# Image-patch tokenizer, token mixer, cross-image bus and MLP with spike counts

A Trainium2 kernel in raw Bass, and a series of changes to it. Each change is traced through the code, then its result is given.

The kernel handles 16 images of 36 tokens in two groups of 10 and 6 images, cut into three token tiles of 120 and two of 108. TensorE multiplies tokenizer and MLP operands as high and low parts. ScalarE rounds the high parts and applies activations, GpSimd forms many of the low parts and the `pow` steps, and VectorE does normalisation, softmax and residual arithmetic. Each engine runs its own straight-line program, and named semaphores count finished steps, so that `t + 1` means tiles 0 to `t` are done. Eight PSUM banks are reused in turn by fixed tables such as `X_BANKS`, `O_AT` and `YT_BANKS`. Dummy matmuls on `warm`, issued by `keep_warm`, keep TensorE busy.

## The inputs

The reference program's inputs, by name, type and shape:

~~~text
x: float32 [16, 3, 96, 96]
L0_tok_W1: float32 [768, 256]
L0_tok_b1: float32 [256]
L0_tok_W2: float32 [256, 256]
L0_tok_b2: float32 [256]
L0_attn_w_norm_in: float32 [256]
L0_attn_w_norm_out: float32 [256]
L0_attn_router_w1: float32 [256, 128]
L0_attn_router_w2: float32 [128, 3]
L0_attn_router_b2: float32 [3]
L0_attn_ttt_w1: float32 [256, 64]
L0_attn_ttt_b1: float32 [64]
L0_attn_ttt_w2: float32 [64, 32]
L0_attn_ttt_b2: float32 [32]
L0_attn_lambdas: float32 [8]
L0_attn_slr_wq1: float32 [256, 32]
L0_attn_slr_wq2: float32 [256, 32]
L0_attn_slr_wk1: float32 [256, 32]
L0_attn_slr_wk2: float32 [256, 32]
L0_attn_slr_wv: float32 [256, 32]
L0_attn_slr_wo: float32 [32, 256]
L0_attn_slr_lam: float32 []
L0_attn_landmarks: float32 [64, 256]
L0_attn_mix_w: float32 [512, 256]
L0_attn_bus_compress: float32 [256, 128]
L0_attn_bus_expand: float32 [128, 256]
L0_attn_bus_publish: float32 [128, 128]
L0_ffn_W_fc: float32 [1024, 256]
L0_ffn_W_proj: float32 [256, 1024]
~~~

## The kernel

This version passes the check below. Parts that the changes do not touch are left out, as marked.

~~~python
from contextlib import ExitStack
import numpy as np
import concourse.bass as bass
from concourse import mybir
ALU = mybir.AluOpType
ACT = mybir.ActivationFunctionType
F32 = mybir.dt.float32
F32R = mybir.dt.float32r
AX = mybir.AxisListType
P = 128
D = 256
DF = D // P
B = 16
GRID = 6
S = GRID * GRID
T = B * S
PATCH = 16
KP = 3 * PATCH * PATCH // P
DH = 32
SLOTS = 64
BUS = 128
F = 1024
MF = F // P
PAIR = 2 * S
NPAIR = B // 2
HALF = 64
HEADS = 8
EPS_LN = 1e-5
EPS_RMS = 1.1920929e-07
BETA, THRESHOLD, NUM_STEPS = 0.9, 1.0, 5
G_IMAGES = (10, 6)
G_TILES = (3, 2)
G_FIRST = (0, G_IMAGES[0])
G_TOKENS = tuple(n * S for n in G_IMAGES)
G_AT = (0, G_TOKENS[0])
NG = len(G_IMAGES)
NB = max(G_IMAGES)
NT = sum(G_TILES)
GT = max(G_TOKENS)
TILES = [(g, G_AT[g] + j * (G_TOKENS[g] // G_TILES[g]), G_TOKENS[g] // G_TILES[g])
         for g in range(NG) for j in range(G_TILES[g])]
TILES_OF = [[t for t, tile in enumerate(TILES) if tile[0] == g] for g in range(NG)]
PAIRS_OF = [range(G_FIRST[g] // 2, (G_FIRST[g] + G_IMAGES[g]) // 2) for g in range(NG)]
NBUF = 3
FILL = (8, 4, 2, 2)
WARM = 10
WC = 512
W2_AT, B2_AT = 0, DF * D
PACK_A = B2_AT + D
VEC = 3 * DF + 3 + 1
QK_AT = 0
V_AT = QK_AT + DF * P
R1_AT = V_AT + DF * DH
LW_AT = R1_AT + DF * P
R2_AT = LW_AT + DF * (SLOTS + DH)
WO_AT = R2_AT + 3
PACK_B = WO_AT + D
BUS_AT = 2 * DF * D
PACK_C = BUS_AT + D + BUS + D
PACK_F = DF * F
PACK_P = MF * D
def group_span(g):
    return slice(G_AT[g], G_AT[g] + G_TOKENS[g])
# ... lines 64 to 83 left out
def build(nc, v_d, pw0_d, pw1_d, a_d, b_d, c_d, f_d, p_d, out_d):
    thresholds = spike_thresholds()
    ctx = ExitStack()
    with ctx:
        def sb(name, shape, dtype=F32):
            return ctx.enter_context(nc.sbuf_tensor(name, shape, dtype))
        def sem(name):
            return ctx.enter_context(nc.semaphore(name))
        W0 = D + G_TOKENS[0]
        PW = KP * (D + T)
# ... lines 94 to 96 left out
        def w1_of(x, k, m):
            return x[:, k * W0 + m * P:k * W0 + (m + 1) * P]
        def patches_of(x, k, g):
            at = k * W0 + D if g == 0 else KP * W0 + k * G_TOKENS[1]
            return x[:, at:at + G_TOKENS[g]]
# ... lines 102 to 152 left out
        Q_AT = [G_AT[g] + g * (HALF - S) for g in range(NG)]
# ... lines 154 to 202 left out
        bank = [ctx.enter_context(nc.psum_tensor(f"bank{i}", [P, 512], F32)) for i in range(8)]
        def ps_z(g, m):
            return bank[2 * g + m][:, 0:G_TOKENS[g]]
        XT_BANKS = [6, 0, 6, 2, 2]
        def ps_h(t):
            return bank[4 + t % 2][:, 0:D]
        def ps_xt(t, f):
            return bank[XT_BANKS[t] + f][:, 0:P]
# ... lines 211 to 215 left out
        def ps_s(g, i):
            n = len(PAIRS_OF[g])
            return bank[6 + i][:, 0:n * S].rearrange("p (j k) -> p j k", j=n)
# ... lines 219 to 223 left out
        PT = [[(0, PAIRS_OF[0][0:3]), (1, PAIRS_OF[0][3:])], [(1, PAIRS_OF[1])]]
        def ps_pt(b, n):
            return bank[b][0:PAIR, 0:n * P].rearrange("p (j q) -> p j q", j=n)
        def ps_c(g):
            return bank[(7, 4)[g]][SLOTS:SLOTS + DH, 0:G_TOKENS[g]]
        O_AT = [(2, 0), (2, D), (3, 0), (6, 0), (6, D)]
        X_BANKS = [2, 0, 3, 6, 7]
        YT_BANKS = [1, 4, 7, 1, 4]
        FC_BANKS = [0, 2, 3]
        Y_BANKS = [6, 7, 1, 4, 5]
        def ps_o(t):
            b_, at = O_AT[t]
            return bank[b_][:, at:at + D]
        def ps_x(t):
            return bank[X_BANKS[t]][:, 0:D]
        def ps_m(g, f):
            return bank[5][:, f * NB:f * NB + G_IMAGES[g]]
        def ps_row(g):
            return bank[5][0:G_IMAGES[g], D:2 * D]
        def ps_yt(t):
            return bank[YT_BANKS[t]][:, 0:D].rearrange("p (f n) -> p f n", f=DF)
        def ps_f(i):
            return bank[FC_BANKS[i % len(FC_BANKS)]][:, 0:G_TOKENS[i // MF]]
        def ps_y(t):
            return bank[Y_BANKS[t]][:, 0:D]
# ... lines 249 to 266 left out
        def by_pool(n):
            return n - n // 3
        block = ctx.enter_context(nc.Block())
        @block.sync
        def _(sp_):
            for k in range(KP):
                sp_.dma_start(pw[:, k * W0:(k + 1) * W0], pw0_d[:, k * W0:(k + 1) * W0]).then_inc(pw0_in[k], 16)
            n = K1 * G_TOKENS[1]
            for h in range(2):
                sp_.dma_start(pw[:, G1 + h * n:G1 + (h + 1) * n], pw1_d[:, h * n:(h + 1) * n]).then_inc(pw1_in[h], 16)
                if h == 0:
                    sp_.dma_start(wa[:, :], a_d).then_inc(s["a_in"], 16)
            sp_.dma_start(wb[:, :], b_d).then_inc(s["b_in"], 16)
            sp_.dma_start(wc[:, :], c_d).then_inc(s["c_in"], 16)
            sp_.wait_ge(s["w1lo_ready"], KP)
            sp_.wait_ge(s["pwlo_ready"], KP + 2)
            sp_.dma_start(wf[:, :], f_d).then_inc(s["f_in"], 16)
            sp_.dma_start(wp[:, :], p_d).then_inc(s["p_in"], 16)
            for t, (_, t0, n) in enumerate(TILES):
                sp_.wait_ge(s["result_ready"], t + 1)
                sp_.dma_start(out_d[t0:t0 + n, :], result[0:n, t, :]).then_inc(s["out_sem"], 16)
            sp_.wait_ge(s["out_sem"], 16 * NT)
        @block.gpsimd
        def _(pool):
            g_ = nc.gpsimd
            g_.memset(warm[:, :], 0.5).then_inc(s["warm_ready"], 1)
            g_.memset(loaded[:, :], 0.0).then_inc(s["warm_ready"], 1)
            for k in range(KP):
                pool.wait_ge(s["pwhi_ready"], k + 1)
                g_.tensor_tensor(pw_lo[:, k * W0:k * W0 + D], pw[:, k * W0:k * W0 + D],
                                 pw_hi[:, k * W0:k * W0 + D].bitcast(F32), ALU.subtract).then_inc(s["w1lo_ready"], 1)
            g_.memset(ident[:, :], 0.0).then_inc(s["const_zero"], 1)
            g_.memset(image_sum[:, :, :], 1.0).then_inc(s["const_zero"], 1)
            g_.memset(image_row[:, :], 1.0).then_inc(s["const_zero"], 1)
            g_.memset(minus_half[:, :], -0.5).then_inc(s["const_ready"], 1)
            g_.memset(var_scale[:, 0:1], 1.0).then_inc(s["const_ready"], 1)
            g_.memset(var_scale[:, 1:2], 1.0 + EPS_RMS).then_inc(s["const_ready"], 1)
            g_.memset(var_shift[:, 0:1], EPS_LN).then_inc(s["const_ready"], 1)
            g_.memset(var_shift[:, 1:2], EPS_RMS * EPS_LN).then_inc(s["const_ready"], 1)
            pool.wait_ge(s["const_zero"], 3)
            g_.affine_select(out=ident[:, :], in_=ident[:, :], compare_op=ALU.not_equal, fill=1.0,
                             base=0, pattern=[[-1, P]], channel_multiplier=1).then_inc(s["const_ready"], 1)
            for g in range(NG):
                t_, n_ = TILES_OF[g][0], TILES[TILES_OF[g][0]][2]
                part = image_sum[:, t_:t_ + G_TILES[g], :]
                g_.affine_select(out=part, in_=part, compare_op=ALU.is_ge, fill=0.0, base=G_AT[g],
# ... lines 313 to 330 left out
            def ln_power(t):
                n = TILES[t][2]
                pool.wait_ge(s["ve_ready"], t + 1)
                g_.tensor_tensor(rs[0:n, t, :], ve[0:n, t, :], minus_half[0:n, :], ALU.pow).then_inc(s["rs_ready"], 1)
            def rms_power(t):
                n = TILES[t][2]
                pool.wait_ge(s["rve_ready"], t + 1)
                g_.tensor_tensor(rr[0:n, t:t + 1], rve[0:n, t:t + 1], minus_half[0:n, 0:1],
                                 ALU.pow).then_inc(s["rr_ready"], 1)
            def add_residual(t):
                n = TILES[t][2]
                pool.wait_ge(s["out2_ready"], t + 1)
                g_.tensor_tensor(h1p[0:n, t, :], out2[0:n, t, :], h0[0:n, t, :], ALU.add).then_inc(s["h1p_ready"], 1)
            def ln2_power(t):
                n = TILES[t][2]
                pool.wait_ge(s["ve2_ready"], t + 1)
                g_.tensor_tensor(rs2[0:n, t:t + 1], ve2[0:n, t:t + 1], minus_half[0:n, 0:1],
                                 ALU.pow).then_inc(s["rs2_ready"], 1)
            def low_part(w, hi, lo, c, hi_ready, lo_ready):
                pool.wait_ge(hi_ready, c + 1)
                at = slice(c * WC, (c + 1) * WC)
                g_.tensor_tensor(lo[:, at], w[:, at], hi[:, at].bitcast(F32), ALU.subtract).then_inc(lo_ready, 1)
            def wf_low(c):
                low_part(wf, wf_hi, wf_lo, c, s["wfhi_ready"], s["wflo_ready"])
            def wp_low(c):
                low_part(wp, wp_hi, wp_lo, c, s["wphi_ready"], s["wplo_ready"])
# ... lines 357 to 369 left out
            for f in range(DF):
                g_.memset(lam_scan[:, f, :].rearrange("p (b s) -> p b s", s=S)[:, :, 0:1],
                          0.0).then_inc(s["lam_ready"], 1)
            g_.tensor_scalar(one_minus_lam[:, :], lam, -1.0, 1.0, ALU.mult, ALU.add).then_inc(s["lam_ready"], 1)
            for t in TILES_OF[1]:
                ln_power(t)
            pool.wait_ge(s["b_in"], 16)
# ... lines 377 to 379 left out
            pool.wait_ge(s["lam_ready"], 2 * DF + 1)
            for f in range(DF):
                g_.tensor_scalar(mix_ssm[:, f, :], mix[:, f, :], one_minus_lam[:, f:f + 1], None,
                                 ALU.mult).then_inc(s["mixs_ready"], 1)
            for c in range(DF * F // WC):
                wf_low(c)
            for t in TILES_OF[0]:
                rms_power(t)
            for t in TILES_OF[0]:
                add_residual(t)
            for c in range(3):
                wp_low(c)
            rms_power(3)
            rms_power(4)
            ln2_power(0)
            ln2_power(1)
            ln2_power(2)
            wp_low(3)
            add_residual(3)
            add_residual(4)
            for t in TILES_OF[1]:
                ln2_power(t)
            for i in range(NG * MF):
                if i % 3 != 2:
                    hid_low(i)
        @block.scalar
        def _(act):
            e = nc.scalar
            act.dma_start(vec[:, :], v_d).then_inc(s["v_in"], 16)
            act.wait_ge(s["warm_ready"], 2)
            e.activation(loaded[:, 0:1], loaded[:, 1:2], ACT.Silu)
            for k in range(KP):
                act.wait_ge(pw0_in[k], 16)
                e.activation(pw_hi[:, k * W0:(k + 1) * W0], pw[:, k * W0:(k + 1) * W0],
                             ACT.Copy).then_inc(s["pwhi_ready"], 1)
            n1 = K1 * G_TOKENS[1]
            for h in range(2):
                act.wait_ge(pw1_in[h], 16)
                e.activation(pw_hi[:, G1 + h * n1:G1 + (h + 1) * n1], pw[:, G1 + h * n1:G1 + (h + 1) * n1],
                             ACT.Copy).then_inc(s["pwhi_ready"], 1)
            def silu(g):
                for m in range(DF):
                    act.wait_ge(s["z_ready"], g * DF + m + 1)
                    e.activation(hidden[:, m, group_span(g)], ps_z(g, m), ACT.Silu,
                                 bias=b1[:, m:m + 1]).then_inc(s["hidden_ready"], 1)
            def normed(t):
                n = TILES[t][2]
                act.wait_ge(s["nm_ready"], t + 1)
                e.activation(xhat[0:n, t, :], h0[0:n, t, :], ACT.Identity, bias=nm[0:n, t, 1:2],
                             scale=rs[0:n, t, 1:2]).then_inc(s["xhat_ready"], 1)
            def layernorm(t):
                n = TILES[t][2]
                e.activation(a[0:n, t, :], h0[0:n, t, :], ACT.Identity, bias=nm[0:n, t, 0:1],
                             scale=rs[0:n, t, 0:1]).then_inc(s["a_ready"], 1)
            def take_xt(t):
                _, t0, n = TILES[t]
                act.wait_ge(s["xt_ready"], t + 1)
                e.activation(xT[:, 0, t0:t0 + n], ps_xt(t, 0)[:, 0:n], ACT.Copy,
                             scale=w_in[:, 0:1]).then_inc(s["xt_act"], 1)
            def take_q(g):
                act.wait_ge(s["qk_ready"], g + 1)
                e.activation(qs[:, Q_AT[g]:Q_AT[g] + G_TOKENS[g]], ps_qk[g][0:2 * DH, :], ACT.Copy,
                             scale=float(DH) ** -0.5).then_inc(s["q_taken"], 1)
            def take_v(g):
                act.wait_ge(s["v_ready"], g + 1)
                j0, n = PAIRS_OF[g][0], len(PAIRS_OF[g])
                e.activation(vs[:, j0:j0 + n, :].rearrange("p j d -> p (j d)"), ps_v[g],
                             ACT.Copy).then_inc(s["v_taken"], 1)
            def router_hidden():
                act.wait_ge(s["r_ready"], 1)
                e.activation(rexp[:, :], ps_hid, ACT.Exp, scale=-1.0 / S).then_inc(s["rexp_ready"], 1)
            def exps(g):
                j0, n = PAIRS_OF[g][0], len(PAIRS_OF[g])
                act.wait_ge(s["sh_ready"], g + 1)
                e.activation(se[:, :, j0:j0 + n, :], sh[:, :, j0:j0 + n, :], ACT.Exp).then_inc(s["se_ready"], 1)
            def exp_router():
                act.wait_ge(s["lg_shift"], 1)
                e.activation(lge[:, :, :], lgd[:, :, :], ACT.Exp).then_inc(s["lg_exp"], 1)
            def exp_arc():
                act.wait_ge(s["arcb_ready"], 1)
                e.activation(arc_e[:, :], ps_arc, ACT.Exp, bias=arc_b[:, :],
                             scale=float(D) ** -0.5, accum_out=arc_s[:, :]).then_inc(s["arce_ready"], 1)
            def take_probs(n_, g, part):
                act.wait_ge(s["pt_ready"], n_ + 1)
                b_, js = PT[g][part]
                e.activation(probs_t[:, js[0]:js[0] + len(js), :].rearrange("k j (i q) -> k j i q", i=2),
                             ps_pt(b_, len(js)).rearrange("k j (i q) -> k j i q", i=2)[:, :, :, 0:S],
                             ACT.Copy).then_inc(s["pt_taken"], 1)
            def squares(t):
                n = TILES[t][2]
                act.wait_ge(s["o_ready"], [1, 1, 2, 3, 3][t])
                if t >= 1:
                    act.wait_ge(s["ssq_ready"], t)
                e.activation(sqj[0:n, :], ps_o(t)[0:n, :], ACT.Square, scale=float(D) ** -0.5,
                             accum_out=ssq[0:n, t:t + 1]).then_inc(s["ssq_ready"], 1)
            def take_row(g):
                nb = G_IMAGES[g]
                act.wait_ge(s["row_ready"], g + 1)
                e.activation(row[0:nb, g, :], ps_row(g), ACT.Copy).then_inc(s["row_taken"], 1)
            def f_high(t):
                _, t0, n = TILES[t]
                act.wait_ge(s["yt_ready"], t + 1)
                e.activation(f_hi[:, :, t0:t0 + n], ps_yt(t)[:, :, 0:n], ACT.Copy).then_inc(s["fhi_ready"], 1)
            def high_part(w, hi, c, ready):
                at = slice(c * WC, (c + 1) * WC)
                e.activation(hi[:, at], w[:, at], ACT.Copy).then_inc(ready, 1)
            def relu_of(i):
                g = i // MF
                act.wait_ge(s["fc_ready"], i + 1)
                if i >= NBUF:
                    act.wait_ge(s["square_ready"], i - NBUF + 1)
                e.activation(relu[:, i % NBUF, 0:G_TOKENS[g]], ps_f(i), ACT.Relu).then_inc(s["relu_ready"], 1)
            def hid_high(i):
                g, m = divmod(i, MF)
                act.wait_ge(s["relu_ready"], i + 1)
                e.activation(hid_hi[:, m, group_span(g)], relu[:, i % NBUF, 0:G_TOKENS[g]],
                             ACT.Square).then_inc(s["hidhi_ready"], 1)
            act.wait_ge(s["v_in"], 16)
            silu(0)
            normed(0)
# ... lines 500 to 511 left out
            exps(0)
            act.wait_ge(s["lw_ready"], 1)
            e.activation(lmwo_mix[:, :], ps_lw, ACT.Copy).then_inc(s["lw_taken"], 1)
            act.wait_ge(s["pe_ready"], 1)
            e.activation(pub_exp[:, :], ps_pe, ACT.Copy).then_inc(s["pe_taken"], 1)
            take_q(1)
            take_v(1)
            act.wait_ge(s["bus_ready"], 1)
            e.activation(bus_w[:, :, :], ps_bus, ACT.Copy).then_inc(s["bus_taken"], 1)
            act.wait_ge(s["f_in"], 16)
            high_part(wf, wf_hi, 0, s["wfhi_ready"])
            take_probs(0, 0, 0)
# ... lines 524 to 531 left out
            high_part(wf, wf_hi, 3, s["wfhi_ready"])
            act.wait_ge(s["p_in"], 16)
            layernorm(1)
            layernorm(2)
            for t in TILES_OF[0]:
                squares(t)
            take_probs(2, 1, 0)
            layernorm(3)
            layernorm(4)
            for c in range(MF * D // WC):
                high_part(wp, wp_hi, c, s["wphi_ready"])
            take_row(0)
            squares(3)
            squares(4)
            f_high(0)
            f_high(1)
            f_high(2)
            relu_of(0)
            take_row(1)
            hid_high(0)
            for i in range(1, NG * MF):
                relu_of(i)
                hid_high(i)
                if i == 3:
                    f_high(3)
                    f_high(4)
        @block.tensor
        def _(pe):
            mm = nc.tensor.matmul
            def mm_split(out, left, right, start, stop):
                mm(out, left[0], right[1], start=start, stop=False)
                mm(out, left[1], right[0], start=False, stop=False)
                return mm(out, left[0], right[0], start=False, stop=stop)
            def keep_warm(b_, n):
                for _ in range(n):
                    mm(bank[b_][:, :], warm[:, 0:P], warm[:, :], start=True, stop=True)
            def tokenizer_up(g, ks):
                for k in ks:
                    if g == 0:
                        pe.wait_ge(s["pwhi_ready"], k + 1)
                        pe.wait_ge(s["w1lo_ready"], k + 1)
                        pe.wait_ge(s["pwlo_ready"], k + 1)
                    elif k % K1 == 0:
                        pe.wait_ge(s["pwhi_ready"], KP + k // K1 + 1)
                        pe.wait_ge(s["pwlo_ready"], KP + k // K1 + 1)
                    for m in range(DF):
                        last = mm_split(ps_z(g, m), (w1_of(pw_hi, k, m), w1_of(pw_lo, k, m)),
                                        (patches_of(pw_hi, k, g), patches_of(pw_lo, k, g)),
                                        start=(k == 0), stop=(k == KP - 1))
                        if k == KP - 1:
                            last.then_inc(s["z_ready"], 1)
# ... lines 583 to 591 left out
            def transposes(out, in_, n):
                for f in range(DF):
                    last = nc.tensor.transpose(out(f)[:, 0:n], in_[0:n, f * P:(f + 1) * P], ident[0:n, 0:n])
                return last
# ... lines 596 to 603 left out
            def queries_keys(g):
                pe.wait_ge(s["xt_act"], TILES_OF[g][-1] + 1)
                pe.wait_ge(s["xt_dve"], TILES_OF[g][-1] + 1)
                if g >= 1:
                    pe.wait_ge(s["q_taken"], g)
# ... lines 609 to 634 left out
            def router_up():
                pe.wait_ge(s["route_ready"], 1)
                for k in range(DF):
                    last = mm(ps_hid, rw1[:, k, :], route[:, k, :], start=(k == 0), stop=(k == DF - 1))
                last.then_inc(s["r_ready"], 1)
# ... lines 640 to 645 left out
            def arc_logits():
                for k in range(DF):
                    last = mm(ps_arc, xT[:, k, S - 1:T:S], lmwo[:, k, 0:SLOTS],
                              start=(k == 0), stop=(k == DF - 1))
                last.then_inc(s["arc_ready"], 1)
            def arc_transpose():
                pe.wait_ge(s["arcp_ready"], 1)
                nc.tensor.transpose(ps_arct, arc_p[:, :], ident[0:B, 0:B]).then_inc(s["arct_ready"], 1)
            def transpose_probs(g):
                pe.wait_ge(s["probs_ready"], 2 * (g + 1))
# ... lines 656 to 665 left out
            def context(g):
                pe.wait_ge(s["v_taken"], g + 1)
                pe.wait_ge(s["pt_taken"], len(PT[0]) if g == 0 else len(PT[0]) + len(PT[1]))
                for jj, j in enumerate(PAIRS_OF[g]):
                    last = mm(ps_c(g)[:, jj * PAIR:(jj + 1) * PAIR], vs[:, j, :], probs_t[:, j, :],
                              start=True, stop=True)
                last.then_inc(s["c_ready"], 1)
# ... lines 673 to 683 left out
            def mixer_end(g):
                pe.wait_ge(s["c_taken"], g + 1)
                pe.wait_ge(s["arc_taken"], 1)
                for t in TILES_OF[g]:
                    _, t0, n = TILES[t]
                    last = mm(ps_o(t)[0:n, :], comb[:, t0:t0 + n], lmwo_mix[:, :],
                              start=False, stop=True, skip_group_check=True)
                    if t + 1 == NT or O_AT[t + 1][0] != O_AT[t][0]:
                        last.then_inc(s["o_ready"], 1)
            def image_means(g, tiles=None):
                for t in tiles or TILES_OF[g]:
                    pe.wait_ge(s["out2_ready"], t + 1)
                    for f in range(DF):
                        n = TILES[t][2]
                        last = mm(ps_m(g, f), out2[0:n, t, f * P:(f + 1) * P],
                                  image_sum[0:n, t, G_FIRST[g]:G_FIRST[g] + G_IMAGES[g]],
                                  start=(t == TILES_OF[g][0] and f == 0), stop=(t == TILES_OF[g][-1]),
                                  skip_group_check=True)
                if t == TILES_OF[g][-1]:
                    last.then_inc(s["m_ready"], 1)
            def bus_rows(g):
                pe.wait_ge(s["mean_ready"], g + 1)
                for k in range(DF):
                    last = mm(ps_row(g), mean[:, g, k, 0:G_IMAGES[g]], bus_w[:, k, :],
                              start=(k == 0), stop=(k == DF - 1))
                last.then_inc(s["row_ready"], 1)
            def bus_spread(g):
                nb = G_IMAGES[g]
                pe.wait_ge(s["row_taken"], g + 1)
                for t in TILES_OF[g]:
                    _, t0, n = TILES[t]
                    at = t0 - G_AT[g]
                    mm(ps_x(t)[0:n, :], image_row[0:nb, at:at + n], row[0:nb, g, :],
                       start=True, stop=True).then_inc(s["x_ready"], 1)
            def transpose_y(t):
                n = TILES[t][2]
                pe.wait_ge(s["yhat_ready"], t + 1)
                before = [None, None, None, 1, 2][t]
                if before:
                    pe.wait_ge(s["flo_ready"], before)
                transposes(lambda f: ps_yt(t)[:, f, :], yhat[:, t, :], n).then_inc(s["yt_ready"], 1)
            def mlp_up(i):
                g, m = divmod(i, MF)
                if m == 0:
                    pe.wait_ge(s["fhi_ready"], TILES_OF[g][-1] + 1)
                    pe.wait_ge(s["flo_ready"], TILES_OF[g][-1] + 1)
                if i >= len(FC_BANKS):
                    pe.wait_ge(s["relu_ready"], i - len(FC_BANKS) + 1)
                for k in range(DF):
                    at = slice(k * F + m * P, k * F + (m + 1) * P)
                    last = mm_split(ps_f(i), (wf_hi[:, at], wf_lo[:, at]),
                                    (f_hi[:, k, group_span(g)], f_lo[:, k, group_span(g)]),
                                    start=(k == 0), stop=(k == DF - 1))
                last.then_inc(s["fc_ready"], 1)
            def mlp_down(t):
                g, t0, n = TILES[t]
                for m in range(MF):
                    if t == TILES_OF[g][0]:
                        i = MF * g + m
                        if i % 3 == 2:
                            pe.wait_ge(s["hidlo_dve"], (i + 1) // 3)
                        else:
                            pe.wait_ge(s["hidlo_pool"], by_pool(i + 1))
                    if m * D % WC == 0 and t == 0:
                        pe.wait_ge(s["wplo_ready"], m * D // WC + 1)
                    at = slice(m * D, (m + 1) * D)
                    last = mm_split(ps_y(t)[0:n, :], (hid_hi[:, m, t0:t0 + n], hid_lo[:, m, t0:t0 + n]),
                                    (wp_hi[:, at], wp_lo[:, at]), start=(m == 0), stop=(m == MF - 1))
                last.then_inc(s["y_ready"], 1)
            pe.wait_ge(s["warm_ready"], 1)
            keep_warm(7, WARM)
            tokenizer_up(0, range(KP))
            tokenizer_up(1, range(2))
            pe.wait_ge(s["a_in"], 16)
            for t in TILES_OF[0]:
                tokenizer_down(t)
            tokenizer_up(1, range(2, KP))
            pe.wait_ge(s["const_ready"], 9)
            transpose_x(0)
            transpose_x(1)
            tokenizer_down(3)
            transpose_x(2)
# ... lines 766 to 777 left out
            last.then_inc(s["lw_ready"], 1)
            mm(ps_pe, publish_t, expand, start=True, stop=True).then_inc(s["pe_ready"], 1)
            queries_keys(1)
            values(1)
            pe.wait_ge(s["lw_taken"], 1)
            pe.wait_ge(s["pe_taken"], 1)
            for f in range(DF):
                last = mm(ps_bus[:, f, :], compress_t[:, f * P:(f + 1) * P], pub_exp[:, :],
                          start=True, stop=True)
            last.then_inc(s["bus_ready"], 1)
            mixer(0, 0, [0])
# ... lines 789 to 796 left out
            mixer(0, 1, [0, 1])
            pe.wait_ge(s["sh_ready"], 2)
            context(0)
            mixer(0, 1, [2])
            arc_transpose()
            mixer_end(0)
            mixer(1, 0)
            transpose_probs(1)
            mixer(1, 1)
            pe.wait_ge(s["lg_added"], 1)
            image_means(0)
            context(1)
            bus_rows(0)
            mixer_end(1)
            bus_spread(0)
            keep_warm(7, FILL[0])
            transpose_y(0)
            transpose_y(1)
            keep_warm(0, FILL[1])
            transpose_y(2)
            keep_warm(2, FILL[2])
            image_means(1)
            keep_warm(2, FILL[3])
            pe.wait_ge(s["wflo_ready"], DF * F // WC)
            for i in range(MF):
                mlp_up(i)
                if i == 0:
                    bus_rows(1)
                if i == 1:
                    bus_spread(1)
                if i == 4:
                    transpose_y(3)
                    transpose_y(4)
            for i in range(MF, 2 * MF):
                mlp_up(i)
            for t in range(NT):
                mlp_down(t)
        @block.vector
        def _(dve):
            v = nc.vector
            for k in range(KP):
                dve.wait_ge(s["pwhi_ready"], k + 1)
                at = slice(k * W0 + D, (k + 1) * W0)
                v.tensor_tensor(pw_lo[:, at], pw[:, at], pw_hi[:, at].bitcast(F32),
                                ALU.subtract).then_inc(s["pwlo_ready"], 1)
            n1 = K1 * G_TOKENS[1]
            for h in range(2):
                dve.wait_ge(s["pwhi_ready"], KP + h + 1)
                at = slice(G1 + h * n1, G1 + (h + 1) * n1)
                v.tensor_tensor(pw_lo[:, at], pw[:, at], pw_hi[:, at].bitcast(F32),
                                ALU.subtract).then_inc(s["pwlo_ready"], 1)
            def h0_add(t):
                n = TILES[t][2]
                dve.wait_ge(s["h_ready"], t + 1)
                v.tensor_tensor(h0[0:n, t, :], ps_h(t)[0:n, :], b2[0:n, :], ALU.add).then_inc(s["h0_ready"], 1)
            def h0_stats(t):
                n = TILES[t][2]
                dve.wait_ge(s["h0_ready"], t + 1)
                v.bn_stats(stats[0:n, t, :], h0[0:n, t, :]).then_inc(s["stats_ready"], 1)
            def h0_moments(t):
                n = TILES[t][2]
                dve.wait_ge(s["stats_ready"], t + 1)
                v.bn_aggr(mv[0:n, t, :], stats[0:n, t, :]).then_inc(s["mv_ready"], 1)
            def h0_var(t):
                n = TILES[t][2]
                dve.wait_ge(s["mv_ready"], t + 1)
                v.scalar_tensor_tensor(ve[0:n, t, :], var_scale[0:n, :], mv[0:n, t, 1:2], var_shift[0:n, :],
                                       ALU.mult, ALU.add).then_inc(s["ve_ready"], 1)
            def neg_mean(t):
                n = TILES[t][2]
                dve.wait_ge(s["rs_ready"], t + 1)
                v.tensor_scalar(nm[0:n, t, :], rs[0:n, t, :], mv[0:n, t, 0:1], -1.0,
                                ALU.mult, ALU.mult).then_inc(s["nm_ready"], 1)
            def take_xt(t):
                _, t0, n = TILES[t]
                dve.wait_ge(s["xt_ready"], t + 1)
                v.tensor_scalar(xT[:, 1, t0:t0 + n], ps_xt(t, 1)[:, 0:n], w_in[:, 1:2], None,
                                ALU.mult).then_inc(s["xt_dve"], 1)
            def take_k(g):
                dve.wait_ge(s["qk_ready"], g + 1)
                v.tensor_copy(ks[:, group_span(g)], ps_qk[g][2 * DH:4 * DH, :]).then_inc(s["k_taken"], 1)
            def route_of():
                for f in range(DF):
                    last = v.tensor_reduce(route[:, f, :], xT[:, f, :].rearrange("p (b s) -> p b s", s=S),
                                           AX.X, ALU.add)
                last.then_inc(s["route_ready"], 1)
# ... lines 883 to 893 left out
            def scan(g, f):
                v.tensor_tensor_scan(ssm[:, f, group_span(g)], lam_scan[:, f, 0:G_TOKENS[g]],
                                     xT[:, f, group_span(g)], 0.0, ALU.mult, ALU.add).then_inc(s["ssm_ready"], 1)
            def make_probs(g):
                j0, n = PAIRS_OF[g][0], len(PAIRS_OF[g])
                dve.wait_ge(s["se_ready"], g + 1)
                v.tensor_reduce(ssum[:, :, j0:j0 + n], se[:, :, j0:j0 + n, :], AX.X, ALU.add).then_inc(s["ssum_ready"], 1)
                dve.wait_ge(s["ssum_ready"], g + 1)
                v.reciprocal(srec[:, :, j0:j0 + n], ssum[:, :, j0:j0 + n]).then_inc(s["srec_ready"], 1)
# ... lines 903 to 913 left out
                for r in range(2):
                    rows = slice(r * HALF, (r + 1) * HALF)
                    v.tensor_tensor(probs[rows, j0:j0 + n, r * S:(r + 1) * S], sp[rows, 0, j0:j0 + n, :],
                                    sp[rows, 1, j0:j0 + n, :], ALU.add).then_inc(s["probs_ready"], 1)
            def router_hidden():
                dve.wait_ge(s["rexp_ready"], 1)
                v.tensor_scalar(rden[:, :], rexp[:, :], 1.0, None, ALU.add).then_inc(s["rden_ready"], 1)
                dve.wait_ge(s["rden_ready"], 1)
                v.reciprocal(rrec[:, :], rden[:, :]).then_inc(s["rrec_ready"], 1)
# ... lines 923 to 925 left out
            def router_shift():
                dve.wait_ge(s["lg_ready"], 1)
                v.tensor_tensor(lg[:, :, :], ps_lg.rearrange("p j b -> p b j"),
                                rb2.unsqueeze(1).to_broadcast([P, B, 3]), ALU.add).then_inc(s["lg_added"], 1)
                dve.wait_ge(s["lg_added"], 1)
                v.tensor_reduce(lgm[:, :], lg[:, :, :], AX.X, ALU.max).then_inc(s["lg_max"], 1)
# ... lines 932 to 934 left out
            def router_gates():
                dve.wait_ge(s["lg_exp"], 1)
                v.tensor_reduce(lgs[:, :], lge[:, :, :], AX.X, ALU.add).then_inc(s["lg_sum"], 1)
                v.tensor_tensor(gsum[:, :], lge[:, :, 1], lge[:, :, 2], ALU.add).then_inc(s["lg_gsum"], 1)
                dve.wait_ge(s["lg_sum"], 1)
                v.reciprocal(lgr[:, :], lgs[:, :]).then_inc(s["lg_rec"], 1)
# ... lines 941 to 956 left out
            def gated_arc():
                dve.wait_ge(s["arct_ready"], 1)
                dve.wait_ge(s["pfull_ready"], 1)
                v.tensor_tensor(comb[0:SLOTS, S - 1:T:S], ps_arct, p_full[0:SLOTS, :],
                                ALU.mult).then_inc(s["arc_taken"], 1)
            def gated_context(g):
                b0, nb = G_FIRST[g], G_IMAGES[g]
                dve.wait_ge(s["gate_ready"], 1)
                dve.wait_ge(s["c_ready"], g + 1)
                v.tensor_tensor(comb[SLOTS:SLOTS + DH, group_span(g)].rearrange("p (b s) -> p b s", s=S),
                                ps_c(g).rearrange("p (b s) -> p b s", s=S),
                                gate[SLOTS:SLOTS + DH, b0:b0 + nb].unsqueeze(2).to_broadcast([DH, nb, S]),
                                ALU.mult).then_inc(s["c_taken"], 1)
            def rms_arg(t):
                n = TILES[t][2]
                dve.wait_ge(s["ssq_ready"], t + 1)
                v.tensor_scalar(rve[0:n, t:t + 1], ssq[0:n, t:t + 1], EPS_RMS, None,
                                ALU.add).then_inc(s["rve_ready"], 1)
            def mixer_out(t):
                n = TILES[t][2]
                dve.wait_ge(s["rr_ready"], t + 1)
                v.scalar_tensor_tensor(rms[0:n, t, :], ps_o(t)[0:n, :], rr[0:n, t:t + 1], w_out[0:n, :],
                                       ALU.mult, ALU.mult).then_inc(s["rms_ready"], 1)
            def mixer_add(t):
                n = TILES[t][2]
                dve.wait_ge(s["rms_ready"], t + 1)
                dve.wait_ge(s["a_ready"], t + 1)
                v.tensor_tensor(out2[0:n, t, :], rms[0:n, t, :], a[0:n, t, :], ALU.add).then_inc(s["out2_ready"], 1)
            def take_mean(g):
                nb = G_IMAGES[g]
                dve.wait_ge(s["m_ready"], g + 1)
                v.tensor_scalar(mean[:, g, :, 0:nb],
                                bank[5][:, 0:DF * NB].rearrange("p (f b) -> p f b", f=DF)[:, :, 0:nb],
                                1.0 / S, 0.1, ALU.mult, ALU.mult).then_inc(s["mean_ready"], 1)
            def h1_add(t):
                n = TILES[t][2]
                dve.wait_ge(s["x_ready"], t + 1)
                dve.wait_ge(s["h1p_ready"], t + 1)
                v.tensor_tensor(h1[0:n, t, :], ps_x(t)[0:n, :], h1p[0:n, t, :], ALU.add).then_inc(s["h1_ready"], 1)
            def h1_stats(t):
                n = TILES[t][2]
                dve.wait_ge(s["h1_ready"], t + 1)
                v.bn_stats(stats2[0:n, t, :], h1[0:n, t, :]).then_inc(s["stats2_ready"], 1)
            def h1_moments(t):
                n = TILES[t][2]
                dve.wait_ge(s["stats2_ready"], t + 1)
                v.bn_aggr(mv2[0:n, t, :], stats2[0:n, t, :]).then_inc(s["mv2_ready"], 1)
            def h1_var(t):
                n = TILES[t][2]
                dve.wait_ge(s["mv2_ready"], t + 1)
                v.tensor_scalar(ve2[0:n, t:t + 1], mv2[0:n, t, 1:2], EPS_LN, None, ALU.add).then_inc(s["ve2_ready"], 1)
            def make_yhat(t):
                n = TILES[t][2]
                dve.wait_ge(s["rs2_ready"], t + 1)
                v.tensor_scalar(yhat[0:n, t, :], h1[0:n, t, :], mv2[0:n, t, 0:1], rs2[0:n, t:t + 1],
                                ALU.subtract, ALU.mult).then_inc(s["yhat_ready"], 1)
            def f_low(t):
                _, t0, n = TILES[t]
                dve.wait_ge(s["fhi_ready"], t + 1)
                v.tensor_tensor(f_lo[:, :, t0:t0 + n], ps_yt(t)[:, :, 0:n], f_hi[:, :, t0:t0 + n].bitcast(F32),
                                ALU.subtract).then_inc(s["flo_ready"], 1)
            def square_of(i):
                g = i // MF
                dve.wait_ge(s["relu_ready"], i + 1)
                if i >= NBUF and (i - NBUF) % 3 != 2:
                    dve.wait_ge(s["hidlo_pool"], by_pool(i - NBUF + 1))
                elif i >= NBUF:
                    dve.wait_ge(s["hidlo_dve"], (i - NBUF + 1) // 3)
                v.tensor_tensor(square[:, i % NBUF, 0:G_TOKENS[g]], relu[:, i % NBUF, 0:G_TOKENS[g]],
                                relu[:, i % NBUF, 0:G_TOKENS[g]], ALU.mult).then_inc(s["square_ready"], 1)
# ... lines 1027 to 1033 left out
            def spikes(t):
# ... lines 1035 to 1038 left out
                for j in range(1, NUM_STEPS):
                    dve.wait_ge(s["count_ready"], NUM_STEPS * t + j)
                    v.scalar_tensor_tensor(count[0:n, t, :], ps_y(t)[0:n, :], thresholds[j],
                                           count[0:n, t, :], ALU.is_gt, ALU.add).then_inc(s["count_ready"], 1)
                dve.wait_ge(s["count_ready"], NUM_STEPS * (t + 1))
                v.scalar_tensor_tensor(result[0:n, t, :], count[0:n, t, :], 1.0 / NUM_STEPS,
                                       h1[0:n, t, :], ALU.mult, ALU.add).then_inc(s["result_ready"], 1)
            dve.wait_ge(s["v_in"], 16)
            v.tensor_scalar(neg_lam[:, :], slr_lam, -1.0, None, ALU.mult).then_inc(s["neg_ready"], 1)
# ... lines 1048 to 1098 left out
            dve.wait_ge(s["b_in"], 16)
            rms_arg(0)
            rms_arg(1)
            mixer_out(0)
            rms_arg(2)
            mixer_out(1)
            mixer_add(0)
            mixer_out(2)
            mixer_add(1)
            mixer_add(2)
            take_mean(0)
            gated_context(1)
            h1_add(0)
            rms_arg(3)
            h1_stats(0)
            h1_add(1)
            h1_moments(0)
            rms_arg(4)
            h1_var(0)
            h1_stats(1)
            h1_add(2)
            h1_moments(1)
            h1_stats(2)
            h1_var(1)
            h1_moments(2)
            mixer_out(3)
            h1_var(2)
            make_yhat(0)
            make_yhat(1)
            mixer_out(4)
            make_yhat(2)
            mixer_add(3)
            f_low(0)
            mixer_add(4)
            f_low(1)
            f_low(2)
            take_mean(1)
            square_of(0)
            h1_add(3)
            h1_add(4)
            h1_stats(3)
            h1_stats(4)
            h1_moments(3)
            h1_moments(4)
            h1_var(3)
            h1_var(4)
            square_of(1)
            make_yhat(3)
            make_yhat(4)
            square_of(2)
            hid_low(2)
            for i in range(3, NG * MF):
# ... lines 1151 to 1159 left out
    def chunks(w):
        w = np.asarray(w)
        return w.reshape(w.shape[0] // P, P, w.shape[1]).transpose(1, 0, 2)
    def flat(w):
        return chunks(w).reshape(P, -1)
    def rows(x, n):
        return np.broadcast_to(np.asarray(x).reshape(1, n), (P, n))
# ... lines 1167 to 1186 left out
def kernel(**inputs):
# ... lines 1188 to 1191 left out
    args = [nc.dram_tensor(n, v.shape, mybir.dt.from_np(v.dtype), kind="ExternalInput").ap()
            for n, v in arrays.items()]
    out = nc.dram_tensor("out_dram", (T, D), F32, kind="ExternalOutput").ap()
# ... lines 1195 to 1198 left out
~~~

## The check

Each version is built for the chip and then run in the instruction-level simulator with its race detector on. The run must end, and the outputs must be finite and agree with the reference within bounds. A version can fail by a data race (a PSUM bank conflict among them), a semaphore race, a deadlock, NaN or inf, wrong values, a read of memory that it has not written, or a refusal by the build. The simulator fills memory that was never written with NaN and refuses most reads of bytes that still belong to an earlier tile.

## Change 1, to the kernel above

~~~diff
--- before.py
+++ after.py
@@ -834,6 +834,7 @@
         @block.vector
         def _(dve):
             v = nc.vector
+            v.memset(warm[:, :], 0.5).then_inc(s["warm_ready"], 1)
             for k in range(KP):
                 dve.wait_ge(s["pwhi_ready"], k + 1)
                 at = slice(k * W0 + D, (k + 1) * W0)
~~~

The change adds a `v.memset` of `warm` at the head of the vector block, incrementing `warm_ready`, beside the GpSimd memsets of `warm` and `loaded`. Two things are to be checked: whether every write of `warm` is ordered against the other writes and against the reads in `keep_warm`, and whether the scalar block's wait for `warm_ready` at 2 implies that `loaded` has been written.

GpSimd's first instruction is `g_.memset(warm[:, :], 0.5)`, and the vector block now begins with `v.memset(warm[:, :], 0.5)`. Both cover the whole of `warm`, and neither has a wait in front of it. The Trainium skill's architecture page says that engines run in parallel and synchronise only through semaphores. Both memsets increment `warm_ready`, but neither writer waits on it, so nothing orders one write against the other. The readers fare no better: `pe.wait_ge(s["warm_ready"], 1)` is met by either memset, and `keep_warm(7, WARM)` can read while the other still writes.

`warm_ready` now receives three increments. The scalar block's `act.wait_ge(s["warm_ready"], 2)` is met by the two writes of `warm` alone, with `loaded` still unwritten when the `ACT.Silu` activation reads it.

Every reader stands behind a wait on `warm_ready`, while both memsets head their queues, so the two unordered writes are met first. Both store 0.5, so on a chip the contents of `warm` would not depend on their order; the race detector refuses the pair regardless.

Verdict: it fails with a data race.

Result: the version failed with a data race.

~~~text
RaceCondition: Single-core race (core 0)
WRITE(warm) without proper synchronization with prior op WRITE(warm) which is Pool instruction #5, but this WRITE is only synchronized with Pool instructions through #4.
Prior Instruction I-80 :  PL Memset out=[dt.bfloat16@warm_set:[[512, 128], [1, 512]]] mode=Const constant=16128  update:S[warm_ready]++1
Current Instruction I-1036 : DVE Memset out=[dt.bfloat16@warm_set:[[512, 128], [1, 512]]] mode=Const constant=16128  update:S[warm_ready]++1
~~~

## Change 2, to the kernel above

~~~diff
--- before.py
+++ after.py
@@ -289,7 +289,6 @@
         @block.gpsimd
         def _(pool):
             g_ = nc.gpsimd
-            g_.memset(warm[:, :], 0.5).then_inc(s["warm_ready"], 1)
             g_.memset(loaded[:, :], 0.0).then_inc(s["warm_ready"], 1)
             for k in range(KP):
                 pool.wait_ge(s["pwhi_ready"], k + 1)
@@ -389,11 +388,11 @@
                 add_residual(t)
             for c in range(3):
                 wp_low(c)
-            rms_power(3)
-            rms_power(4)
             ln2_power(0)
             ln2_power(1)
+            rms_power(3)
             ln2_power(2)
+            rms_power(4)
             wp_low(3)
             add_residual(3)
             add_residual(4)
@@ -476,6 +475,10 @@
                 nb = G_IMAGES[g]
                 act.wait_ge(s["row_ready"], g + 1)
                 e.activation(row[0:nb, g, :], ps_row(g), ACT.Copy).then_inc(s["row_taken"], 1)
+            def take_h1(t):
+                n = TILES[t][2]
+                act.wait_ge(s["x_ready"], t + 1)
+                e.activation(h1[0:n, t, :], ps_x(t)[0:n, :], ACT.Copy).then_inc(s["h1_ready"], 1)
             def f_high(t):
                 _, t0, n = TILES[t]
                 act.wait_ge(s["yt_ready"], t + 1)
@@ -541,6 +544,8 @@
             for c in range(MF * D // WC):
                 high_part(wp, wp_hi, c, s["wphi_ready"])
             take_row(0)
+            for t in TILES_OF[0]:
+                take_h1(t)
             squares(3)
             squares(4)
             f_high(0)
@@ -552,6 +557,9 @@
             for i in range(1, NG * MF):
                 relu_of(i)
                 hid_high(i)
+                if i == 1:
+                    take_h1(3)
+                    take_h1(4)
                 if i == 3:
                     f_high(3)
                     f_high(4)
@@ -707,6 +715,10 @@
                     last = mm(ps_row(g), mean[:, g, k, 0:G_IMAGES[g]], bus_w[:, k, :],
                               start=(k == 0), stop=(k == DF - 1))
                 last.then_inc(s["row_ready"], 1)
+            def residual(t):
+                n = TILES[t][2]
+                pe.wait_ge(s["h1p_ready"], [2, 2, 3, 5, 5][t])
+                mm(ps_x(t)[0:n, :], ident[0:n, 0:n], h1p[0:n, t, :], start=True, stop=False)
             def bus_spread(g):
                 nb = G_IMAGES[g]
                 pe.wait_ge(s["row_taken"], g + 1)
@@ -714,7 +726,7 @@
                     _, t0, n = TILES[t]
                     at = t0 - G_AT[g]
                     mm(ps_x(t)[0:n, :], image_row[0:nb, at:at + n], row[0:nb, g, :],
-                       start=True, stop=True).then_inc(s["x_ready"], 1)
+                       start=False, stop=True).then_inc(s["x_ready"], 1)
             def transpose_y(t):
                 n = TILES[t][2]
                 pe.wait_ge(s["yhat_ready"], t + 1)
@@ -750,7 +762,7 @@
                     last = mm_split(ps_y(t)[0:n, :], (hid_hi[:, m, t0:t0 + n], hid_lo[:, m, t0:t0 + n]),
                                     (wp_hi[:, at], wp_lo[:, at]), start=(m == 0), stop=(m == MF - 1))
                 last.then_inc(s["y_ready"], 1)
-            pe.wait_ge(s["warm_ready"], 1)
+            pe.wait_ge(s["warm_ready"], 2)
             keep_warm(7, WARM)
             tokenizer_up(0, range(KP))
             tokenizer_up(1, range(2))
@@ -806,9 +818,12 @@
             pe.wait_ge(s["lg_added"], 1)
             image_means(0)
             context(1)
+            residual(0)
             bus_rows(0)
+            residual(1)
+            residual(2)
+            bus_spread(0)
             mixer_end(1)
-            bus_spread(0)
             keep_warm(7, FILL[0])
             transpose_y(0)
             transpose_y(1)
@@ -822,6 +837,8 @@
                 mlp_up(i)
                 if i == 0:
                     bus_rows(1)
+                    residual(3)
+                    residual(4)
                 if i == 1:
                     bus_spread(1)
                 if i == 4:
@@ -834,6 +851,7 @@
         @block.vector
         def _(dve):
             v = nc.vector
+            v.memset(warm[:, :], 0.5).then_inc(s["warm_ready"], 1)
             for k in range(KP):
                 dve.wait_ge(s["pwhi_ready"], k + 1)
                 at = slice(k * W0 + D, (k + 1) * W0)
@@ -988,11 +1006,6 @@
                 v.tensor_scalar(mean[:, g, :, 0:nb],
                                 bank[5][:, 0:DF * NB].rearrange("p (f b) -> p f b", f=DF)[:, :, 0:nb],
                                 1.0 / S, 0.1, ALU.mult, ALU.mult).then_inc(s["mean_ready"], 1)
-            def h1_add(t):
-                n = TILES[t][2]
-                dve.wait_ge(s["x_ready"], t + 1)
-                dve.wait_ge(s["h1p_ready"], t + 1)
-                v.tensor_tensor(h1[0:n, t, :], ps_x(t)[0:n, :], h1p[0:n, t, :], ALU.add).then_inc(s["h1_ready"], 1)
             def h1_stats(t):
                 n = TILES[t][2]
                 dve.wait_ge(s["h1_ready"], t + 1)
@@ -1108,25 +1121,22 @@
             mixer_add(2)
             take_mean(0)
             gated_context(1)
-            h1_add(0)
+            h1_stats(0)
+            h1_stats(1)
+            h1_moments(0)
+            h1_stats(2)
+            h1_var(0)
+            h1_moments(1)
             rms_arg(3)
-            h1_stats(0)
-            h1_add(1)
-            h1_moments(0)
-            rms_arg(4)
-            h1_var(0)
-            h1_stats(1)
-            h1_add(2)
-            h1_moments(1)
-            h1_stats(2)
             h1_var(1)
             h1_moments(2)
-            mixer_out(3)
+            rms_arg(4)
             h1_var(2)
             make_yhat(0)
             make_yhat(1)
+            mixer_out(3)
+            make_yhat(2)
             mixer_out(4)
-            make_yhat(2)
             mixer_add(3)
             f_low(0)
             mixer_add(4)
@@ -1134,8 +1144,6 @@
             f_low(2)
             take_mean(1)
             square_of(0)
-            h1_add(3)
-            h1_add(4)
             h1_stats(3)
             h1_stats(4)
             h1_moments(3)
~~~

The change moves the `warm` memset to VectorE, replaces `h1_add` with a PSUM accumulation by `residual` and `bus_spread` that `take_h1` copies out, and reorders work on several engines. Two things are to be checked: whether each `ps_x` bank is free when `residual` starts and undisturbed until `take_h1` reads it, and whether the waits in the new engine orders form no cycle.

`X_BANKS` puts tiles 0 to 4 in banks 2, 0, 3, 6 and 7. By `O_AT`, bank 2 held mixer sums of tiles 0 and 1, bank 3 of tile 2, bank 6 of tiles 3 and 4. `h1p_ready` follows `mixer_out`'s read through `rms_ready` and `out2_ready`, and `[2, 2, 3, 5, 5][t]` covers each bank. `context(0)` passed `pt_taken` at 2 for bank 0; `mlp_up(0)` passed `flo_ready` at 3 for bank 7. Later writers, such as `keep_warm(0, FILL[1])`, follow `transpose_y`, whose `yhat_ready` stems from `h1_ready`.

`bus_spread(0)` needs `take_row(0)`, which precedes `take_h1(0)`. `mixer_end(1)` needs `gated_context(1)`, which precedes `h1_stats(0)`. VectorE issues `rms_arg(3)`, `rms_arg(4)` and `h1_var(0)` to `h1_var(2)` before `make_yhat(0)`, so GpSimd's five powers need no later VectorE step. `take_h1(3)` needs `bus_spread(1)`, after `mlp_up(1)`, and precedes `relu_of(3)`, ScalarE's first wait on `square_ready`.

At the start, VectorE's memset of `warm` precedes its wait for `pwhi_ready`, and with GpSimd's `loaded` it makes the 2 that both `warm_ready` waits ask for.

Verdict: it passes the check.

Result: the version passed the check.

## Change 3, to the kernel above

~~~diff
--- before.py
+++ after.py
@@ -389,11 +389,11 @@
                 add_residual(t)
             for c in range(3):
                 wp_low(c)
-            rms_power(3)
-            rms_power(4)
             ln2_power(0)
             ln2_power(1)
+            rms_power(3)
             ln2_power(2)
+            rms_power(4)
             wp_low(3)
             add_residual(3)
             add_residual(4)
@@ -476,6 +476,10 @@
                 nb = G_IMAGES[g]
                 act.wait_ge(s["row_ready"], g + 1)
                 e.activation(row[0:nb, g, :], ps_row(g), ACT.Copy).then_inc(s["row_taken"], 1)
+            def take_h1(t):
+                n = TILES[t][2]
+                act.wait_ge(s["x_ready"], t + 1)
+                e.activation(h1[0:n, t, :], ps_x(t)[0:n, :], ACT.Copy).then_inc(s["h1_ready"], 1)
             def f_high(t):
                 _, t0, n = TILES[t]
                 act.wait_ge(s["yt_ready"], t + 1)
~~~

The change interleaves GpSimd's `rms_power(3)` and `rms_power(4)` with the first three `ln2_power` calls, and defines `take_h1` in the scalar block. Two things are to be checked: whether the new GpSimd order forms no wait cycle with VectorE's order of `h1_var`, `mixer_out` and `make_yhat`, and whether `h1` and `h1_ready` receive exactly one write and one increment per tile.

GpSimd now runs `ln2_power(0)`, `ln2_power(1)`, `rms_power(3)`, `ln2_power(2)`, `rms_power(4)`, which wait for `ve2_ready` 1 and 2, `rve_ready` 4, `ve2_ready` 3 and `rve_ready` 5. VectorE issues `rms_arg(3)`, `rms_arg(4)`, `h1_var(0)` and `h1_var(1)` before `mixer_out(3)`, its first wait on any of these results. So the first three powers complete, `rr_ready` reaches 4 and `mixer_out(3)` proceeds.

`h1_var(2)` comes next on VectorE and brings `ve2_ready` to 3, which releases `ln2_power(2)` and then `rms_power(4)`. `make_yhat(0)` and `make_yhat(1)` need `rs2_ready` at 1 and 2, already given; `mixer_out(4)` needs `rr_ready` at 5 and `make_yhat(2)` needs `rs2_ready` at 3, both free of later VectorE steps. No circle forms.

For `h1`, the vector block calls `h1_add(0)` to `h1_add(4)`, each writing its own `h1[0:n, t, :]` and adding one to `h1_ready`. The diff adds the definition of `take_h1` and no call, so it issues no write and no increment. Five writes and five increments stand against waits of `t + 1`.

Verdict: it passes the check.

Result: the version passed the check.
